# A change to a kernel

A Trainium2 kernel in raw Bass. Each change is traced through the code before it is run; then its result is given, and at the end why.

## The inputs

From the reference program:

~~~python
kernel_name = 'mk_vit_tower_d2_tok_img1024_r4_b74220'
~~~

The reference program's inputs, by name, type and shape:

~~~text
x: float32 [16, 3, 96, 96]
L0_tok_W1: float32 [768, 256]
L0_tok_b1: float32 [256]
L0_tok_W2: float32 [256, 256]
L0_tok_b2: float32 [256]
L0_attn_qkv_w: float32 [256, 768]
L0_attn_qkv_b: float32 [768]
L0_attn_out_w: float32 [256, 256]
L0_attn_out_b: float32 [256]
L0_attn_w1: float32 [256, 1024]
L0_attn_b1: float32 [1024]
L0_attn_w2: float32 [1024, 256]
L0_attn_b2: float32 [256]
L0_attn_g1: float32 [256]
L0_attn_be1: float32 [256]
L0_attn_g2: float32 [256]
L0_attn_be2: float32 [256]
L0_ffn_shared_up: float32 [2, 128, 256]
L0_ffn_shared_down: float32 [2, 256, 128]
L0_ffn_routed_up: float32 [16, 128, 256]
L0_ffn_routed_down: float32 [16, 256, 128]
L0_ffn_router_w: float32 [16, 256]
L1_attn_Wq: float32 [256, 256]
L1_attn_bq: float32 [256]
L1_attn_Wk: float32 [256, 256]
L1_attn_bk: float32 [256]
L1_attn_Wv: float32 [256, 256]
L1_attn_bv: float32 [256]
L1_attn_Wo: float32 [256, 256]
L1_attn_bo: float32 [256]
L1_ffn_in_proj_w: float32 [4, 768, 256]
L1_ffn_in_proj_b: float32 [4, 768]
L1_ffn_out_proj_w: float32 [4, 256, 256]
L1_ffn_out_proj_b: float32 [4, 256]
L1_ffn_ln1_w: float32 [4, 256]
L1_ffn_ln1_b: float32 [4, 256]
L1_ffn_lin1_w: float32 [4, 1024, 256]
L1_ffn_lin1_b: float32 [4, 1024]
L1_ffn_lin2_w: float32 [4, 256, 1024]
L1_ffn_lin2_b: float32 [4, 256]
L1_ffn_ln2_w: float32 [4, 256]
L1_ffn_ln2_b: float32 [4, 256]
L1_ffn_gate_w: float32 [4, 256]
L1_ffn_gate_b: float32 [4]
~~~

## The kernel

This version passes the check below. Parts that the changes do not touch are left out, as marked.

~~~python
from collections import Counter
from contextlib import ExitStack
import numpy as np
import concourse.bass as bass
from concourse import mybir
F32 = mybir.dt.float32
F32R = mybir.dt.float32r
ALU = mybir.AluOpType
ACT = mybir.ActivationFunctionType
AX = mybir.AxisListType
P = 128
D = 256
C = D // P
IMAGES = 16
TOK = 36
HALVES = 2
HI = IMAGES // HALVES
NT = HI * TOK
HD = 16
HC = P // HD
PATCH = 768
KP = PATCH // P
FF = 1024
ROUTED, SHARED, TOPK = 16, 2, 4
EXPERTS, TOP2 = 4, 2
LN_EPS = 1e-5
ATTN_EPS = 1e-6
GROUPS = [(0, 3), (3, 3), (6, 2)]
SLOTS = 3
PITCH = SLOTS * TOK
MARGIN = (SLOTS - 1) * TOK
PADDED = MARGIN + HI * PITCH
TILE = 512
RING = 5
STAGES = 2
RT = 96
RB = NT // RT
UB = 4
WB = 4
HID = 8
def bias_columns():
    names = [("tok_b1", 2), ("tok_b2", 2), ("l0_qk_b", 4), ("l0_out_b", 2), ("l0_b1", 8), ("l0_b2", 2),
             ("g1", 2), ("be1", 2), ("g2", 2), ("be2", 2), ("l1_out_b", 2)]
    for e in range(EXPERTS):
        names += [(f"e{e}_qk_b", 4), (f"e{e}_out_b", 2), (f"e{e}_b1", 8), (f"e{e}_b2", 2),
                  (f"e{e}_g1", 2), (f"e{e}_be1", 2), (f"e{e}_g2", 2), (f"e{e}_be2", 2)]
    at, out = 0, {}
    for name, n in names:
        out[name] = (at, n)
        at += n
    return out, at
TOK_TILES = (PATCH + D) * D // (P * TILE)
ATT_ALONE = 4 * D * D // (P * TILE)
BLOCK_TILES = ATT_ALONE + 2 * D * FF // (P * TILE)
MOE_TILES = SHARED + ROUTED
ATT_TILES = [TOK_TILES] + [TOK_TILES + BLOCK_TILES + MOE_TILES + ATT_ALONE + e * BLOCK_TILES for e in range(EXPERTS)]
K_MEAN = 0
K_BLOCK = K_MEAN + P
K_DELTA = K_BLOCK + PITCH
K_IDENT = K_DELTA + TOK
K_FIRST = K_IDENT + P
K_EYE8 = K_FIRST + RB * ROUTED
K_ONES = K_EYE8 + HI
K_SHAPE = K_ONES + P
def shape_constants():
    k = np.zeros((P, K_SHAPE), np.float32)
    k[:, K_MEAN:K_MEAN + P] = 1.0 / D
    r = np.arange(PITCH)
    k[:PITCH, K_BLOCK:K_BLOCK + PITCH] = r[:, None] // TOK == r[None] // TOK
    k[:PITCH, K_DELTA:K_DELTA + TOK] = r[:, None] % TOK == np.arange(TOK)[None]
    k[:, K_IDENT:K_IDENT + P] = np.eye(P)
    k[:, K_FIRST:K_FIRST + RB * ROUTED] = np.arange(RB * ROUTED) % ROUTED != 0
    k[:HI, K_EYE8:K_EYE8 + HI] = np.eye(HI)
    k[:, K_ONES:K_ONES + P] = 1.0
    return k
def build_tower(nc, patches, weights, biases, vbias, hbias, router, gate, gate_b, constants, out, mixed):
    bcol, nbias = bias_columns()
    tiles = weights.shape[1] // TILE
    with ExitStack() as ctx:
        def sb(name, shape, dt=F32):
            return ctx.enter_context(nc.sbuf_tensor(name, shape, dt))
        def sem(name):
            return ctx.enter_context(nc.semaphore(name))
        u_ring = [ctx.enter_context(nc.psum_tensor(f"u_ring{i}", [P, TILE], F32)) for i in range(UB)]
        w_ring = [ctx.enter_context(nc.psum_tensor(f"w_ring{i}", [P, TILE], F32)) for i in range(WB)]
# ... lines 86 to 100 left out
        t1 = sb("t1", [P, HALVES, C, NT])
# ... lines 102 to 122 left out
        sel_n = sb("sel_n", [RT, 4])
        sel_c = sb("sel_c", [RT, RB * ROUTED])
        top = sb("top", [RT, RB, 8])
        xm = sb("xm", [P, HALVES, C, HI])
        lg1 = sb("lg1", [HI, HALVES, 8])
        gl = sb("gl", [HI, HALVES, EXPERTS])
        ge = sb("ge", [HI, HALVES, EXPERTS])
        top1 = sb("top1", [HI, HALVES, 8])
        wx = sb("wx", [HI, HALVES, EXPERTS, HI])
        wimg = sb("wimg", [P, HALVES, EXPERTS, HI])
        with nc.sbuf_tensor("gb", [P, 2, NT], F32) as gb, \
                nc.sbuf_tensor("gth", [ROUTED, HALVES, NT], F32R) as gth, \
                nc.sbuf_tensor("gtl", [ROUTED, HALVES, NT], F32R) as gtl:
            pass
        qks = sb("qks", [P, C, 3, NT], F32R)
        with nc.sbuf_tensor("patch_raw", [P, HALVES, KP, NT], F32) as patch_raw, \
                nc.sbuf_tensor("patch_h", [P, HALVES, KP, NT], F32R) as patch_h, \
                nc.sbuf_tensor("patch_l", [P, HALVES, KP, NT], F32R) as patch_l:
            pass
        with nc.sbuf_tensor("head_products", [PITCH, 2, HD ** 3], F32) as head_products:
            pass
        qkx = sb("qkx", [P, HC, C, 3, NT], F32R)
        with nc.sbuf_tensor("av", [P, C, HC, NT], F32) as av:
            pass
        hid = sb("hid", [P, HID, 2, NT], F32R)
        k_dma = sem("k_dma")
        patch_dma = [sem(f"patch_dma{hv}") for hv in range(HALVES)]
        stage_dma = [sem(f"stage_dma{i}") for i in range(STAGES)]
        aid_dma = [sem(f"aid_dma{i}") for i in range(STAGES)]
        w_high = sem("w_high")
        w_ready = sem("w_ready")
        w_used = sem("w_used")
        k_ready = sem("k_ready")
        zeroed = sem("zeroed")
        patch_split = sem("patch_split")
        u_full, u_taken = sem("u_full"), sem("u_taken")
        d_full, d_taken = sem("d_full"), sem("d_taken")
        a_split = sem("a_split")
        norm_in = sem("norm_in")
        squared = sem("squared")
        act_out = sem("act_out")
        dve_in = sem("dve_in")
        dve_step = sem("dve_step")
        qk_split = sem("qk_split")
        pads_ready = sem("pads_ready")
        hb_dma = sem("hb_dma")
        ho_ready = sem("ho_ready")
        h_soft = sem("h_soft")
        h_mixed = sem("h_mixed")
        mixed_dma = sem("mixed_dma")
        back_dma = [sem(f"back_dma{i}") for i in range(2)]
        vb_dma = sem("vb_dma")
        qk_dma = [sem(f"qk_dma{c}") for c in range(C)]
        v_split = sem("v_split")
        v_dma = [sem(f"v_dma{c}") for c in range(C)]
        mx_ready = sem("mx_ready")
        r_ready = sem("r_ready")
        ps_ready = sem("ps_ready")
        av_dma = [[sem(f"av_dma{hv}_{c}") for c in range(C)] for hv in range(HALVES)]
        hid_ready = sem("hid_ready")
        hid_used = sem("hid_used")
        gate_ready = sem("gate_ready")
        xm_ready = sem("xm_ready")
        wx_ready = sem("wx_ready")
        out_ready = sem("out_ready")
        out_dma = sem("out_dma")
        flat = "p h c n -> p (h c n)"
        hb = xr[:].rearrange(flat)[:, 0:3 * D]
        hq = t2[0:PITCH].rearrange(flat)[:, 0:4 * D]
        hp = av[0:PITCH].rearrange("p c s n -> p (c s n)")[:, 0:HD ** 3]
        hv_p = head_products
        units = [(hv, g) for hv in range(HALVES) for g in range(len(GROUPS))]
        cube = [HD, HD, HD]
        SHARE = 6
        def value_products(u, heads):
            m, na = GROUPS[units[u][1]][1] * TOK, heads.stop - heads.start
            val = hq[0:m, D * (2 + u % 2):D * (3 + u % 2)].rearrange("p (b d) -> p d b", d=HD)
            shape = [m, na, HD, HD]
            return (hv_p[0:m, u % 2].rearrange("p (a d b) -> p a d b", a=HD, b=HD)[:, heads],
                    (h_s(u).rearrange("p (a b) -> p a b", b=HD)[:, heads].unsqueeze(2).to_broadcast(shape),
                     val.unsqueeze(1).to_broadcast(shape)))
        def h_s(u):
            return e_t[0:GROUPS[units[u][1]][1] * TOK, u % 2, 0:D]
        block = ctx.enter_context(nc.Block())
        def bc(name, i):
            return bias[:, bcol[name][0] + i:bcol[name][0] + i + 1]
        class Tally:
            def __init__(self, eng):
                self.eng, self.n = eng, Counter()
            def up(self, s, by=1):
                self.n[s.name] += by
                return s, by
            def more(self, s, by=1):
                self.n[s.name] += by
                self.eng.wait_ge(s, self.n[s.name])
            def own(self, s):
                self.eng.wait_ge(s, self.n[s.name])
            def room(self, s, used, size):
                if used >= size:
                    self.eng.wait_ge(s, used - size + 1)
        steps = [(hv, c, g) for hv in range(HALVES) for c in range(C) for g in range(len(GROUPS))]
        J, G = len(steps), len(GROUPS)
        ROUNDS = range(-2, J + 1)
        STAGE = {G - 3 + G * c: c for c in range(C)}
        PREPARE = {G - 2 + G * c: c for c in range(C)}
        N2_VAR = -1
        GATE_LOGITS = -2
        OUT_P = 2 * J // 3 + 1
        N1_VAR = OUT_P + 2
        FF_TILES = [("up", 0), ("up", 1), ("down", 0), ("up", 2), ("down", 1), ("down", 2), ("up", 3), ("down", 3)]
        LEAD, BETWEEN = 5, 3
        FF_REST = ([(1, i) for i in range(LEAD)]
                   + [(hv, i) for i in range(LEAD, len(FF_TILES)) for hv in range(HALVES)])
        FF_ORDER = [(0, i) for i in range(LEAD)] + FF_REST
        LATE = 2 * sum(way == "up" for way, _ in FF_TILES[BETWEEN:LEAD])
        made = [(hv, FF_TILES[i][1]) for hv, i in FF_ORDER if FF_TILES[i][0] == "up"]
        eaten = [(hv, FF_TILES[i][1]) for hv, i in FF_ORDER if FF_TILES[i][0] == "down"]
        aided = {blk: [i for i in range(ATT_TILES[blk] + ATT_ALONE + RING, ATT_TILES[blk] + BLOCK_TILES + RING - 1)
                       if i < tiles] for blk in range(1 + EXPERTS)}
        MOE_AHEAD, moe_tile = RING - 2, ATT_TILES[0] + BLOCK_TILES
        moe_aided = {e: moe_tile + e + MOE_AHEAD for e in range(1, MOE_TILES)}
        all_aided = list(range(STAGES)) + [i for blk in aided for i in aided[blk]] + list(moe_aided.values())
        EARLY = range(2, 1 + EXPERTS)
        def u_rounds(softmax, before, base):
            u, out = base + 2 * C + HALVES * before, {}
            for j in ROUNDS:
                if 0 <= j + 1 < J:
                    u += 1
                    out["scores", steps[j + 1][:2]] = u
                u += softmax and 0 <= j < J
                if 0 <= j - 1 < J:
                    hv, c, g = steps[j - 1]
                    u += GROUPS[g][1]
                    out[hv, c] = u
                u += 2 * (j in STAGE) + HALVES * (before and j == N2_VAR) + (j == N1_VAR)
            return out, u + 2
        norm_u, ff_u = HALVES, HALVES * FF // P
        av_full = []
        banks_u = HALVES * C + 2 * norm_u
        for blk in range(1 + EXPERTS):
            products_at, banks_u = u_rounds(blk > 0, blk > 1, banks_u)
            av_full.append(products_at)
            banks_u += ff_u
            if blk == 0:
                banks_u += norm_u + HALVES * (SHARED + 2 * ROUTED) + 2 * norm_u
        @block.gpsimd
        def _(pool):
            def load(i):
                pool.dma_start(stage[:, i % STAGES], weights[:, TILE * i:TILE * (i + 1)]
                               ).then_inc(stage_dma[i % STAGES], 16)
            t = Tally(pool)
            def expand_v(c):
                for s in range(SLOTS):
                    r = slice(TOK * s, TOK * (s + 1))
                    g = sum(ni > s for _, ni in GROUPS)
                    to, come = (ap[:, 0:g].bitcast(F32).rearrange("p g (l d) -> p (g l) d", l=2)[:, :, P * c:P * (c + 1)]
                                for ap in (vm[r, s], vs[r]))
                    pool.dma_start(to, come).then_inc(v_dma[c], 16)
            first_tile = {}
            for blk in range(1 + EXPERTS):
                first_tile[ATT_TILES[blk] + RING] = (blk, 0)
                first_tile[ATT_TILES[blk] + RING + C + 1] = (blk, 1)
            for z in (qpad, kpad):
                nc.gpsimd.memset(z[:].bitcast(F32), 0.0).then_inc(zeroed, 1)
            for i in range(tiles):
                if i == ATT_TILES[0] + 3:
                    pool.wait_ge(u_full, HALVES * C)
                    nc.gpsimd.memset(qkx[:].bitcast(F32), 0.0).then_inc(zeroed, 1)
                if i == ATT_TILES[1] - ATT_ALONE + RING:
                    for u, (hv, g) in enumerate(units):
                        m = GROUPS[g][1] * TOK
                        pool.wait_ge(h_soft, u + 1)
                        mine = HD if u < len(units) - 1 else SHARE
                        p4, args = value_products(u, slice(0, mine))
                        nc.gpsimd.tensor_tensor(p4, *args, ALU.mult).then_inc(h_mixed, 1)
                        if mine == HD:
                            pool.wait_ge(h_mixed, 2 * u + 1)
                            nc.gpsimd.tensor_tensor(p4[..., 0:HD // 2], p4[..., 0:HD // 2], p4[..., HD // 2:],
                                                    ALU.add).then_inc(h_mixed, 1)
                    pool.wait_ge(ho_ready, len(units))
                    nc.gpsimd.memset(qkx[:].bitcast(F32).rearrange("p s c i n -> p (s c i n)")[:, 0:2 * HD ** 3], 0.0
                                     ).then_inc(zeroed, 1)
                if i in first_tile:
                    blk, part = first_tile[i]
                    if part == 0:
                        t.more(v_split)
                        for c in range(C):
                            expand_v(c)
                        t.more(v_split)
                        pool.wait_ge(u_taken, av_full[blk][0, 0])
                        expand_v(0)
                    else:
                        pool.wait_ge(u_taken, av_full[blk][0, 1])
                        expand_v(1)
                raw = stage[:, i % STAGES]
                if i in all_aided:
                    t.more(w_high)
                else:
                    t.more(stage_dma[i % STAGES], 16)
                    if i >= RING:
                        pool.wait_ge(w_used, i - RING + 1)
                    nc.gpsimd.tensor_copy(wh[:, i % RING], raw).then_inc(w_ready, 1)
                    pool.wait_ge(w_ready, 2 * i + 1)
                nc.gpsimd.tensor_tensor(wl[:, i % RING], raw, wh[:, i % RING].bitcast(F32),
                                        ALU.subtract).then_inc(w_ready, 1 + (i in all_aided))
                if i + STAGES < tiles and i + STAGES not in all_aided:
                    pool.wait_ge(w_ready, 2 * (i + 1))
                    load(i + STAGES)
        @block.sync
        def _(sp):
            t = Tally(sp)
            for i in range(STAGES):
                sp.dma_start(stage[:, i], weights[:, TILE * i:TILE * (i + 1)]).then_inc(aid_dma[i], 16)
            sp.dma_start(patch_raw[:, 0], patches[0]).then_inc(patch_dma[0], 16)
            for dst, src in ((kshape, constants), (bias, biases), (rt_raw, router), (gt, gate)):
                sp.dma_start(dst[:], src).then_inc(k_dma, 16)
            sp.dma_start(gtb[:], gate_b.partition_broadcast(P)).then_inc(k_dma, 16)
            sp.dma_start(patch_raw[:, 1], patches[1]).then_inc(patch_dma[1], 16)
            sp.dma_start(vb[:, 0], vbias[0].partition_broadcast(P)).then_inc(vb_dma, 16)
            for n in range(1 + EXPERTS):
# ... lines 343 to 357 left out
                def extract(blk, hv, c):
                    sp.wait_ge(u_taken, av_full[blk][hv, c])
                    for s in range(HC):
                        r = slice(HD * s, HD * (s + 1))
                        sp.dma_start(t1[r, hv, c], av[r, c, s]).then_inc(av_dma[hv][c], 16)
                if n == 1:
                    sp.wait_ge(zeroed, 4)
                def expand(c, scored=None):
                    t.more(qk_split)
                    if scored:
                        sp.wait_ge(u_taken, scored)
                    for s in range(HC):
                        r = slice(HD * s, HD * (s + 1))
                        sp.dma_start(qkx[r, s, c].bitcast(F32), qks[r, c].bitcast(F32)).then_inc(qk_dma[c], 16)
# ... lines 372 to 382 left out
                for i in aided[n] + (list(moe_aided.values()) if n == 0 else []):
                    if n + 1 in EARLY and i == aided[n][-1]:
                        expand(0)
                    sp.wait_ge(w_ready, 2 * (i - STAGES + 1))
# ... lines 387 to 393 left out
        def _(pe):
            t = Tally(pe)
            n = Counter()
            def u_bank():
                t.room(u_taken, n["u"], UB)
                n["u"] += 1
                return u_ring[(n["u"] - 1) % UB]
            def d_bank():
                t.room(d_taken, n["d"], WB)
                n["d"] += 1
                return w_ring[(n["d"] - 1) % WB]
            def product(o, lhs, rhs, start, stop):
                first = nc.tensor.matmul(o, lhs[0], rhs[0], start=start, stop=False)
                second = nc.tensor.matmul(o, lhs[0], rhs[1], start=False, stop=False)
                if n["tiles_done"]:
                    first.then_inc(w_used, n["tiles_done"])
                    n["tiles_done"] = 0
                if n["hid_done"]:
                    second.then_inc(hid_used, n["hid_done"])
                    n["hid_done"] = 0
                return nc.tensor.matmul(o, lhs[1], rhs[0], start=False, stop=stop)
            def tile(i):
                pe.wait_ge(w_ready, 2 * (n["tile"] + i + 1))
                return (n["tile"] + i) % RING
            def done(k):
                n["tile"] += k
                n["tiles_done"] += k
            def w(s, col, width=P):
                return wh[:, s, col:col + width], wl[:, s, col:col + width]
            def a(hv, k, cols=slice(0, NT)):
                return ah[:, hv, k, cols], al[:, hv, k, cols]
            def feature_mean(o, src, full):
                for k in range(C):
                    last = nc.tensor.matmul(o[:, 0:NT], kshape[:, K_MEAN:K_MEAN + P], src[:, k],
                                            start=(k == 0), stop=(k == C - 1))
                last.then_inc(full, 1)
            def mean(src, hv, added=None):
                if added:
                    pe.wait_ge(d_taken, added)
                else:
                    t.more(norm_in)
                feature_mean(d_bank(), src[:, hv], d_full)
            def variance(hv):
                t.more(squared)
                feature_mean(u_bank(), t2[:, hv], u_full)
            def norms(src, residual):
                ends = [n["d"] - C * (HALVES - 1 - hv) if residual else None for hv in range(HALVES)]
                for hv in range(HALVES):
                    mean(src, hv, ends[hv])
                for hv in range(HALVES):
                    variance(hv)
            def linear2(hv, s, bank, full):
                for m in range(2):
                    o = bank()[:, 0:NT]
                    for k in range(C):
                        last = product(o, w(s, P * (2 * m + k)), a(hv, k), k == 0, k == C - 1)
                    last.then_inc(full, 1)
                return last
            def prepare(hv, c, with_v=True, with_qk=True, ahead=0):
                if with_qk:
                    if c == 0:
                        t.more(a_split)
                    for i in range(2):
# ... lines 457 to 459 left out
                        last.then_inc(u_full, 1)
                if c == 0 and with_v:
                    s = tile(2)
                    for i0, ni in GROUPS:
# ... lines 464 to 468 left out
            def image_logits():
                t.more(xm_ready)
                for hv in range(HALVES):
                    o = d_bank()[0:HI, 0:EXPERTS]
                    for k in range(C):
                        last = nc.tensor.matmul(o, xm[:, hv, k], gt[:, EXPERTS * k:EXPERTS * (k + 1)],
                                                start=(k == 0), stop=(k == C - 1))
                    last.then_inc(d_full, 1)
            def spread_gates():
                t.more(wx_ready)
                for hv in range(HALVES):
                    nc.tensor.matmul(d_bank()[:, 0:EXPERTS * HI], kshape[0:HI, K_ONES:K_ONES + P],
                                     wx[:, hv].rearrange("i e j -> i (e j)"), start=True, stop=True).then_inc(d_full, 1)
            def attention(blk):
                softmax, before = blk > 0, blk > 1
                first, xr_before = n["tile"], n["d"]
                scores = {}
                def out_proj(hv):
                    t.more(a_split)
                    n["tile"] = first + 3
                    linear2(hv, tile(0), d_bank, d_full)
                    n["tile"] = first
                    return n["d"]
                def images(step):
                    hv, c, g = step
                    i0, ni = GROUPS[g]
                    for i in range(ni):
                        at = PITCH * (i0 + i) + MARGIN - TOK * i
                        yield (slice(at, at + ni * TOK), slice(TOK * (i0 + i), TOK * (i0 + i + 1)),
                               i == 0, i == ni - 1)
# ... lines 499 to 507 left out
                for j in ROUNDS:
                    if j + 2 < J:
                        hv, c, g = steps[j + 2]
                        r = slice(0, GROUPS[g][1] * TOK)
                        if g == 0 and softmax:
                            t.more(pads_ready)
                            t.more(qk_dma[c], 16 * HC)
                        if softmax:
                            o = d_bank()[r, 0:HC * TOK]
                            for padded, own, start, stop in images(steps[j + 2]):
                                last = nc.tensor.matmul(o, qpad[:, c, padded], qkx[:, :, c, 2, own], start=start, stop=stop)
                            last.then_inc(d_full, 1)
                    if 0 <= j + 1 < J:
                        hv, c, g = steps[j + 1]
                        r = slice(0, GROUPS[g][1] * TOK)
                        if g == 0 and not softmax:
                            t.more(pads_ready)
                            t.more(qk_dma[c], 16 * HC)
                        o = u_bank()[r, 0:HC * TOK]
                        for padded, own, start, stop in images(steps[j + 1]):
                            last = product(o, (kpad[:, 0, c, padded], kpad[:, 1, c, padded]),
                                           (qkx[:, :, c, 0, own], qkx[:, :, c, 1, own]), start, stop and not softmax)
                        if softmax:
                            t.more(mx_ready)
                            last = nc.tensor.matmul(o, block_w[r, r], mx[r, (j + 1) % 2], start=False, stop=True)
                        last.then_inc(u_full, 1)
                        scores[j + 1] = n["u"]
                    if 0 <= j < J:
                        r = slice(0, GROUPS[steps[j][2]][1] * TOK)
                        pe.wait_ge(u_taken, scores[j])
                        o = (u_bank() if softmax else d_bank())[r, 0:HC * TOK]
                        nc.tensor.matmul(o, kshape[r, K_BLOCK:K_BLOCK + r.stop], e_t[r, j % 2], start=True, stop=True
                                         ).then_inc(u_full if softmax else d_full, 1)
                    if 0 <= j - 1 < J:
                        hv, c, g = steps[j - 1]
# ... lines 543 to 547 left out
                        for i in range(ni):
                            o = u_bank()[:, 0:HC * TOK]
                            product(o, (vm[r, i, g, P * c:P * (c + 1)], vm[r, i, g, D + P * c:D + P * (c + 1)]),
                                    (eh[r, (j - 1) % 3], el[r, (j - 1) % 3]), True, True
                                    ).then_inc(u_full, 1)
                    if j in STAGE:
                        prepare(1, STAGE[j], with_v=False)
                    if j in PREPARE:
                        prepare(1, PREPARE[j], with_qk=False)
                        if PREPARE[j] == C - 1:
                            n["tiles_done"] += 3
                    if before and j == N2_VAR:
                        for hv in range(HALVES):
                            variance(hv)
                    if blk == 1 and j == GATE_LOGITS:
                        image_logits()
                    if blk == 1 and j == GATE_LOGITS + 2:
                        spread_gates()
                    if j == OUT_P:
# ... lines 567 to 591 left out
                for hv, i in FF_REST:
                    if (hv, i) == (0, len(FF_TILES) - 1) and blk + 1 in EARLY:
                        prepare(0, 0, with_v=False, ahead=len(FF_TILES))
                    ff(hv, i)
                end()
            def feed_forward():
                acc, before = {}, t.n[hid_ready.name]
                slots = {pair: 2 * k for k, pair in enumerate(made)}
                def fold(hv):
                    acc[hv] = [d_bank() for _ in range(C)]
                def tile_products(hv, i):
# ... lines 603 to 606 left out
                    else:
                        for b in range(2):
                            block = slots[hv, p] + b
                            pe.wait_ge(hid_ready, before + block + 1)
                            for m in range(C):
                                last = product(acc[hv][m][:, 0:NT], w(s, P * (2 * b + m)),
                                               (hid[:, block % HID, 0], hid[:, block % HID, 1]),
                                               p == 0 and b == 0, p == len(FF_TILES) // 2 - 1 and b == 1)
                                if p == len(FF_TILES) // 2 - 1 and b == 1:
                                    last.then_inc(d_full, 1)
                            n["hid_done"] += 1
                    if hv == HALVES - 1:
                        n["tiles_done"] += 1
                def end():
                    n["tile"] += len(FF_TILES)
                    n["hid"] += 2 * len(made)
                    t.up(hid_ready, 2 * len(made))
                return tile_products, fold, end
            def back(u):
                if u >= 0:
                    m = GROUPS[units[u][1]][1] * TOK
                    t.more(back_dma[u % 2], 16)
                    for c in range(C):
                        nc.tensor.transpose(d_bank()[:, 0:m], rs[0:m, u % 2, P * c:P * (c + 1)],
                                            kshape[0:m, K_IDENT:K_IDENT + m]).then_inc(d_full, 1)
# ... lines 632 to 671 left out
            E = SHARED + ROUTED
            for e in range(E + 1):
                if e < E:
                    s = tile(1 if e else 0)
                    for hv in range(HALVES):
# ... lines 677 to 680 left out
                        if e >= SHARED:
                            if e == SHARED and hv == 0:
                                pe.wait_ge(d_taken, gates)
                            r = e - SHARED
# ... lines 685 to 727 left out
        def _(act):
            t = Tally(act)
            n = Counter()
            def bank():
                t.more(u_full)
                n["u"] += 1
                return u_ring[(n["u"] - 1) % UB]
            def rsqrt(hv):
                o = bank()[:, 0:NT]
                nc.scalar.activation(rstd[:, hv], o, ACT.Ln, bias=eps_t[:, 0:1]).then_inc(*t.up(u_taken))
                t.own(u_taken)
                nc.scalar.activation(rstd[:, hv], rstd[:, hv], ACT.Exp, scale=-0.5).then_inc(*t.up(r_ready))
            def squares(hv, mean_taken=d_taken, _one=1):
                t.more(dve_in)
                for c, s in enumerate((mean_taken, squared)):
                    nc.scalar.activation(t2[:, hv, c], t1[:, hv, c], ACT.Square).then_inc(s, 1)
            def affine(hv, g, b):
                t.more(dve_in)
                for c in range(C):
                    last = nc.scalar.activation(ah[:, hv, c], t2[:, hv, c], ACT.Identity,
                                                scale=bc(g, c), bias=bc(b, c))
                last.then_inc(*t.up(act_out))
            def norms(g=None, b=None):
                for hv in range(HALVES):
                    squares(hv)
                for hv in range(HALVES):
                    rsqrt(hv)
                if g:
                    for hv in range(HALVES):
                        affine(hv, g, b)
            def round_tile(i):
                t.more(aid_dma[i % STAGES], 16)
                if i >= RING:
                    act.wait_ge(w_used, i - RING + 1)
                nc.scalar.activation(wh[:, i % RING], stage[:, i % STAGES], ACT.Copy).then_inc(w_high, 1)
            def attention(blk, qk_bias, norm1, before, f, b1):
                softmax = blk > 0
                def prepare(hv, c, qk_bias=qk_bias):
                    for i, dst in ((0, t1), (1, t2)):
                        o = bank()[:, 0:NT]
                        nc.scalar.activation(dst[:, hv, c], o, ACT.Identity, bias=bc(qk_bias, 2 * i + c)
                                             ).then_inc(*t.up(u_taken))
                    if not softmax:
                        for _m in range(2):
                            t.more(dve_in)
                            nc.scalar.activation(xr[:, hv, c], xr[:, hv, c], ACT.Exp).then_inc(*t.up(act_out))
# ... lines 774 to 783 left out
                for j in ROUNDS:
                    if j == N1_VAR:
                        squares(0)
                    if 0 <= j + 1 < J:
# ... lines 788 to 790 left out
                        n["e"] += 1
                        score_f, sc = (ACT.Exp, HD ** -0.5) if softmax else (ACT.Identity, 1.0)
                        nc.scalar.activation(e_t[r, (j + 1) % 2], o, score_f, scale=sc).then_inc(*t.up(u_taken))
                    if softmax and 0 <= j < J:
                        r = slice(0, GROUPS[steps[j][2]][1] * TOK)
                        o = bank()[r, 0:HC * TOK]
# ... lines 797 to 800 left out
                    if 0 <= j - 1 < J:
# ... lines 802 to 807 left out
                        for i in range(ni):
                            o = bank()[:, 0:HC * TOK].rearrange("p (s q) -> p s q", q=TOK)
                            at = TOK * (i0 + i)
                            nc.scalar.activation(av[:, c, :, at:at + TOK], o, ACT.Copy
                                                 ).then_inc(*t.up(u_taken))
                    if blk == 1 and j == GATE_LOGITS + 1:
                        for hv in range(HALVES):
                            t.more(dve_in)
                            nc.scalar.activation(ge[:, hv], gl[:, hv], ACT.Exp).then_inc(*t.up(act_out))
                    if j in STAGE:
                        prepare(1, STAGE[j])
                    if before and j == N2_VAR:
                        for hv in range(HALVES):
                            rsqrt(hv)
# ... lines 822 to 825 left out
                def hiddens(k):
                    for _ in range(k):
                        hidden(f, todo.pop(0))
# ... lines 829 to 832 left out
                hiddens(LATE)
                if not softmax:
                    nc.scalar.preload_act_table_set("natural_log_exp_and_others")
                rsqrt(1)
# ... lines 837 to 847 left out
            def hidden(f, b):
                o = bank()[:, 0:NT]
                t.room(hid_ready, n["hf"], 2)
                nc.scalar.activation(hf[:, n["hf"] % 2], o, f, **({"bias": b} if b is not None else {})
                                     ).then_inc(*t.up(u_taken))
                n["hf"] += 1
# ... lines 854 to 888 left out
        def _(dve):
# ... lines 890 to 892 left out
            def step(ins):
                ins.then_inc(*t.up(dve_step))
                t.own(dve_step)
            def tell(ins, s):
                ins.then_inc(*t.up(s))
                t.own(s)
            def banks(k=1):
                n["u"] += k
            def taken():
                n["u"] += 1
                dve.wait_ge(u_taken, n["u"])
            def bank():
                t.more(d_full)
                n["d"] += 1
                return w_ring[(n["d"] - 1) % WB]
            def take(ins):
                ins.then_inc(*t.up(d_taken))
                t.own(d_taken)
            def split(src, hv):
                step(v.tensor_copy(ah[:, hv], src))
                tell(v.tensor_tensor(al[:, hv], src, ah[:, hv].bitcast(F32), ALU.subtract), a_split)
            def affine(dst, hv, g, b):
                for c in range(C):
                    step(v.tensor_scalar(dst[:, hv, c], t2[:, hv, c], bc(g, c), bc(b, c), ALU.mult, ALU.add))
            def low(src, hv, g, b):
                affine(src, hv, g, b)
                t.more(act_out)
                tell(v.tensor_tensor(al[:, hv], src[:, hv], ah[:, hv].bitcast(F32), ALU.subtract), a_split)
            def center(src, hv, from_u=False):
                if from_u:
                    n["u"] += 1
                    dve.wait_ge(u_full, n["u"])
                    o = u_ring[(n["u"] - 1) % UB][:, 0:NT]
                else:
                    o = bank()[:, 0:NT]
                    t.up(d_taken)
                tell(v.tensor_tensor(t1[:, hv], src[:, hv], o.unsqueeze(1).to_broadcast([P, C, NT]), ALU.subtract),
                     dve_in)
            def normal(dst, hv, s=None):
                t.more(r_ready)
                ins = v.tensor_tensor(dst[:, hv], t1[:, hv], rstd[:, hv].unsqueeze(1).to_broadcast([P, C, NT]), ALU.mult)
                if s is not None:
                    tell(ins, s)
                else:
                    step(ins)
            def norms(src, dst, g=None, b=None, last=False, then=None):
                for hv in range(HALVES):
                    center(src, hv)
                banks(HALVES)
                for hv in range(HALVES):
                    normal(t2 if g else dst, hv, then if last or not g else dve_in)
                if g:
                    for hv in range(HALVES):
                        (affine if last else low)(dst, hv, g, b)
            def residual(dst, src, b, halves=range(HALVES)):
                for hv in halves:
                    for c in range(C):
                        o = bank()[:, 0:NT]
                        if b:
                            take(v.scalar_tensor_tensor(dst[:, hv, c], o, bc(b, c), src[:, hv, c], ALU.add, ALU.add))
                        else:
                            take(v.tensor_tensor(dst[:, hv, c], o, src[:, hv, c], ALU.add))
            def gated(e, hv):
                for c in range(C):
                    step(v.tensor_tensor(by_image(rstd[:])[:, c], by_image(xr[:, hv])[:, c],
                                         wimg[:, hv, e].unsqueeze(2).to_broadcast([P, HI, TOK]), ALU.mult))
                last = v.tensor_tensor(h[:, hv], h[:, hv], rstd[:], ALU.add)
                if e == EXPERTS - 1:
                    tell(last, out_ready)
                else:
                    step(last)
            def images(ap):
                return ap[:, :, MARGIN:PADDED].rearrange("p c (i w) -> p c i w", w=PITCH)[:, :, :, 0:TOK]
            def by_image(ap):
                return ap.rearrange("p c (i q) -> p c i q", q=TOK)
            def image_gates(stage):
                for hv in range(HALVES):
                    if stage == 0:
                        step(v.tensor_reduce(xm[:, hv], by_image(x[:, hv]), AX.X, ALU.add))
                        ins = v.tensor_scalar(xm[:, hv], xm[:, hv], 1.0 / TOK, None, ALU.mult)
                        if hv:
                            tell(ins, xm_ready)
                        else:
                            step(ins)
                    if stage == 1:
                        step(v.memset(lg1[:, hv], -3e38))
                        take(v.tensor_tensor(lg1[:, hv, 0:EXPERTS], bank()[0:HI, 0:EXPERTS], gtb[0:HI], ALU.add))
                        step(v.max(top1[:, hv], lg1[:, hv]))
                        tell(v.tensor_scalar(gl[:, hv], lg1[:, hv, 0:EXPERTS], top1[:, hv, 0:1], None, ALU.subtract),
                             dve_in)
                    if stage == 2:
                        t.more(act_out)
                        ex, total = ge[:, hv], sel_n[0:HI, 0:1]
                        step(v.tensor_reduce(total, ex, AX.X, ALU.add))
                        step(v.reciprocal(total, total))
                        step(v.tensor_scalar(ex, ex, total, None, ALU.mult))
                        keep = select(lg1[:, hv, 0:EXPERTS], top1[:, hv:hv + 1, TOP2 - 1:TOP2],
                                      kshape[0:HI, K_FIRST:K_FIRST + EXPERTS], TOP2, HI, 1, EXPERTS,
                                      sm[0:HI, 0:2 * EXPERTS].rearrange("p (a n) -> p a n", a=2))
                        step(v.tensor_tensor(keep, keep, ex, ALU.mult))
                        ins = v.tensor_tensor(wx[:, hv], keep.unsqueeze(2).to_broadcast([HI, EXPERTS, HI]),
                                              kshape[0:HI, K_EYE8:K_EYE8 + HI].unsqueeze(1)
                                              .to_broadcast([HI, EXPERTS, HI]), ALU.mult)
                        if hv:
                            tell(ins, wx_ready)
                        else:
                            step(ins)
                    if stage == 3:
                        o = bank()[:, 0:EXPERTS * HI].rearrange("p (e i) -> p e i", i=HI)
                        take(v.tensor_copy(wimg[:, hv], o))
            def attention(softmax, src, blk, res, out_b, norm_dst, norm1):
                before = blk > 1
                def prepare(hv, c, with_v=True, with_qk=True):
                    if with_qk:
                        stage_qk(hv, c)
                        pad_qk(hv, c)
                    if with_v and c == 0:
                        prepare_v(hv)
                def stage_qk(hv, c):
                    banks(2)
                    dve.wait_ge(u_taken, n["u"])
                    q, k, ex = t1[:, hv, c], t2[:, hv, c], xr[:, hv, c]
                    if not softmax:
                        for m in (q, k):
                            tell(v.tensor_scalar(ex, m, 0.0, None, ALU.min), dve_in)
                            t.more(act_out)
                            step(v.scalar_tensor_tensor(m, m, 0.0, ex, ALU.max, ALU.add))
                    if n["att", c]:
                        dve.wait_ge(qk_dma[c], 16 * HC * n["att", c])
                    n["att", c] += 1
                    step(v.tensor_copy(qks[:, c, 0], q))
                    step(v.tensor_copy(qks[:, c, 2], k))
                    tell(v.tensor_tensor(qks[:, c, 1], q, qks[:, c, 0].bitcast(F32), ALU.subtract), qk_split)
                def pad_qk(hv, c):
                    q, k = t1[:, hv, c], t2[:, hv, c]
                    row = lambda ap: ap.rearrange("p (i q) -> p i q", q=TOK)
                    v.tensor_copy(images(kpad[:, 0])[:, c], row(k))
                    ins = v.tensor_tensor(images(kpad[:, 1])[:, c], row(k), row(qks[:, c, 2].bitcast(F32)), ALU.subtract)
                    if softmax:
                        ins = v.tensor_copy(images(qpad)[:, c], row(q))
                    tell(ins, pads_ready)
                def prepare_v(hv):
                    dve.wait_ge(vb_dma, 16 * (blk + 1))
                    for d in range(C):
                        if n["vs"]:
                            dve.wait_ge(v_dma[d], 16 * SLOTS * n["vs"])
                    n["vs"] += 1
                    for g, (i0, ni) in enumerate(GROUPS):
                        r = slice(0, ni * TOK)
                        o = bank()[r, 0:D]
                        take(v.tensor_tensor(vf[r], o, vb[r, blk % 2], ALU.add))
                        step(v.tensor_copy(vs[r, g, 0:D], vf[r]))
                        last = v.tensor_tensor(vs[r, g, D:2 * D], vf[r], vs[r, g, 0:D].bitcast(F32), ALU.subtract)
                        if g < len(GROUPS) - 1:
                            step(last)
                    tell(last, v_split)
                def own_products(hv):
                    for c in range(C):
                        t.more(av_dma[hv][c], 16 * HC)
                    split(t1[:, hv], hv)
                if softmax and blk not in EARLY:
                    split(src[:, 0], 0)
                if blk not in EARLY:
                    prepare(0, 0)
                prepare(0, 1)
                if before:
                    for hv in range(HALVES):
                        center(xr, hv, from_u=True)
                if blk in EARLY:
                    prepare(0, 0, with_qk=False)
                for j in ROUNDS:
                    if blk == 1 and 0 <= j - GATE_LOGITS < 4:
                        image_gates(j - GATE_LOGITS)
                    if before and j == N2_VAR + 1:
                        for hv in range(HALVES):
                            normal(t2, hv)
                            affine(xr, hv, f"e{blk - 2}_g2", f"e{blk - 2}_be2")
                    if before and j == N2_VAR + 2:
                        for hv in range(HALVES):
                            gated(blk - 2, hv)
                    if j == OUT_P:
                        own_products(0)
                    if j == OUT_P + 1:
                        residual(xr, res, out_b, [0])
                    if j == N1_VAR:
                        center(xr, 0)
                    if j == N1_VAR + 1:
                        normal(t2, 0, dve_in)
                    if softmax and j + 2 < J:
                        m = GROUPS[steps[j + 2][2]][1] * TOK
                        lim = shift[0:m, j % 2]
                        o = bank()[0:m, 0:HC * TOK].rearrange("p (s k) -> p s k", k=TOK)
                        v.tensor_reduce(lim, o, AX.X, ALU.max, negate=True).then_inc(*t.up(d_taken))
                    banks(0 <= j + 1 < J)
                    scores_u = n["u"]
                    if 0 <= j < J:
                        r = slice(0, GROUPS[steps[j][2]][1] * TOK)
                        i = j % 2
                        if softmax:
                            banks()
                            t.more(r_ready)
                        else:
                            o = bank()[r, 0:HC * TOK]
                            take(v.tensor_scalar(rs[r, i], o, ATTN_EPS, None, ALU.max))
                            step(v.reciprocal(rs[r, i], rs[r, i]))
                        v.tensor_tensor(e_t[r, i], e_t[r, i], rs[r, i], ALU.mult).then_inc(*t.up(dve_step))
                    if softmax and j + 2 < J:
                        t.own(d_taken)
                        v.tensor_tensor(mx[0:m, j % 2],
                                        kshape[0:m, K_DELTA:K_DELTA + TOK].unsqueeze(1).to_broadcast([m, HC, TOK]),
                                        lim.unsqueeze(2).to_broadcast([m, HC, TOK]), ALU.mult
                                        ).then_inc(*t.up(mx_ready))
                    if 0 <= j < J:
                        t.own(dve_step)
                        step(v.tensor_copy(eh[r, j % 3], e_t[r, i]))
                        tell(v.tensor_tensor(el[r, j % 3], e_t[r, i], eh[r, j % 3].bitcast(F32), ALU.subtract), ps_ready)
                    if 0 <= j - 1 < J:
                        banks(GROUPS[steps[j - 1][2]][1])
                    if j in STAGE:
                        if softmax and STAGE[j] == 0:
                            split(src[:, 1], 1)
                        stage_qk(1, STAGE[j])
                    if j in PREPARE:
                        dve.wait_ge(u_taken, scores_u)
                        pad_qk(1, PREPARE[j])
                        prepare(1, PREPARE[j], with_qk=False)
                    if before and j == N2_VAR:
                        banks(HALVES)
                    if j == N1_VAR:
                        banks()
                low(norm_dst, 0, *norm1)
                first, blocks = n["hid"], iter(range(2 * len(made)))
                def hiddens(k):
                    for _ in range(k):
                        b = next(blocks)
                        used = first - 1 if b < HID else first + 2 * eaten.index(made[(b - HID) // 2]) + b % 2
                        hidden(False, b % HID, used)
                dve.wait_ge(av_dma[1][0], t.n[av_dma[1][0].name] + 16 * HC)
                hiddens(4)
                own_products(1)
                residual(xr, res, out_b, [1])
                center(xr, 1, from_u=True)
                hiddens(LATE)
                banks()
                normal(t2, 1, dve_in)
                low(norm_dst, 1, *norm1)
                hiddens(2 * len(made) - 6 - LATE)
                if blk + 1 in EARLY:
                    split(src[:, 0], 0)
                hiddens(2)
                if blk + 1 in EARLY:
                    prepare(0, 0, with_v=False)
            def hidden(by_gate, slot=None, used=None):
                taken()
                i = n["hid"] % 2
                if by_gate:
                    taken()
                    step(v.tensor_tensor(hf[:, i], hf[:, i], gb[:, n["gb"] % 2], ALU.mult))
                    n["gb"] += 1
                if slot is None:
                    slot, used = n["hid"] % HID, n["hid"] - HID
                if used >= 0:
                    dve.wait_ge(hid_used, used + 1)
                n["hid"] += 1
                step(v.tensor_copy(hid[:, slot, 0], hf[:, i]))
                tell(v.tensor_tensor(hid[:, slot, 1], hf[:, i], hid[:, slot, 0].bitcast(F32), ALU.subtract), hid_ready)
            def select(values, least, first, count, m, nb, ne, work):
                view = values.rearrange("p (b e) -> p b e", e=ne)
                lim = least.to_broadcast([m, nb, ne])
                w3 = [work[:, i].rearrange("p (b e) -> p b e", e=ne) for i in range(2)]
                step(v.tensor_tensor(w3[0], view, lim, ALU.is_gt))
                step(v.tensor_tensor(w3[1], view, lim, ALU.is_equal))
                step(v.tensor_reduce(sel_n[0:m, 0:nb], w3[0], AX.X, ALU.add))
                step(v.tensor_tensor_scan(sel_c[0:m, 0:nb * ne], first, work[:, 1], 0.0, ALU.mult, ALU.add))
                c3 = sel_c[0:m, 0:nb * ne].rearrange("p (b e) -> p b e", e=ne)
                step(v.tensor_tensor(c3, c3, sel_n[0:m, 0:nb].unsqueeze(2).to_broadcast([m, nb, ne]), ALU.add))
                step(v.scalar_tensor_tensor(work[:, 1], sel_c[0:m, 0:nb * ne], float(count), work[:, 1],
                                            ALU.is_le, ALU.mult))
                step(v.tensor_tensor(work[:, 0], work[:, 0], work[:, 1], ALU.add))
                return work[:, 0]
            def mixed_out(u):
                m = GROUPS[units[u][1]][1] * TOK
                n["groups"] += 1
                if n["groups"] > 1:
                    dve.wait_ge(mixed_dma, 16 * n["images"])
                n["images"] += GROUPS[units[u][1]][1]
                left = HD // 2
                if u == len(units) - 1:
                    left = HD
                    p4, args = value_products(u, slice(SHARE, HD))
                    step(v.tensor_tensor(p4, *args, ALU.mult))
                dve.wait_ge(h_mixed, 2 * (u + 1) - (left == HD))
                tell(v.tensor_reduce(vf[0:m].rearrange("p (a d) -> p a d", d=HD),
                                     hv_p[0:m, u % 2].rearrange("p (a d b) -> p a d b", a=HD, b=HD)[..., 0:left],
                                     AX.X, ALU.add), ho_ready)
            def over_heads(u):
                m = GROUPS[units[u][1]][1] * TOK
                own = [0, D, D * (2 + u % 2)]
                if u >= 2:
                    dve.wait_ge(h_mixed, 2 * (u - 2) + 1)
                for i, at in enumerate(own):
                    take(v.tensor_tensor(hq[0:m, at:at + D], bank()[0:m, 0:D], hb[0:m, D * i:D * (i + 1)], ALU.add))
                q, k = (hq[0:m, D * i:D * (i + 1)].rearrange("p (a d) -> p a d", d=HD) for i in range(2))
                p4 = hp[0:m].rearrange("p (a b d) -> p a b d", a=HD, b=HD)
                s3 = h_s(u).rearrange("p (a b) -> p a b", b=HD)
                lim = shift[0:m].rearrange("p i s -> p (i s)")
                step(v.tensor_tensor(p4, q.unsqueeze(2).to_broadcast([m] + cube),
                                     k.unsqueeze(1).to_broadcast([m] + cube), ALU.mult))
                step(v.tensor_reduce(s3, p4, AX.X, ALU.add))
                step(v.tensor_reduce(lim, s3, AX.X, ALU.max))
                tell(v.tensor_tensor(s3, s3, lim.unsqueeze(2).to_broadcast([m, HD, HD]), ALU.subtract), dve_in)
                if u >= 2:
                    mixed_out(u - 2)
                t.more(act_out)
                step(v.tensor_reduce(lim, s3, AX.X, ALU.add))
                step(v.reciprocal(lim, lim))
                tell(v.tensor_tensor(s3, s3, lim.unsqueeze(2).to_broadcast([m, HD, HD]), ALU.mult), h_soft)
            def heads_back(u):
                if u >= 0:
                    hv, g = units[u]
                    i0, ni = GROUPS[g]
                    for c in range(C):
                        take(v.tensor_copy(t1[:, hv, c, TOK * i0:TOK * (i0 + ni)], bank()[:, 0:ni * TOK]))
            def split_patches(hv):
                dve.wait_ge(patch_dma[hv], 16)
                step(v.tensor_copy(patch_h[:, hv], patch_raw[:, hv]))
                tell(v.tensor_tensor(patch_l[:, hv], patch_raw[:, hv], patch_h[:, hv].bitcast(F32), ALU.subtract),
                     patch_split)
# ... lines 1221 to 1229 left out
            for hv in range(HALVES):
                banks(C)
                dve.wait_ge(u_taken, n["u"])
                split(t1[:, hv], hv)
            for hv in range(HALVES):
                for c in range(C):
# ... lines 1236 to 1244 left out
            for hv in range(HALVES):
                split(x[:, hv], hv)
            for hv in range(HALVES):
                o = bank()[0:RT, 0:RB * ROUTED]
# ... lines 1249 to 1272 left out
            for hv in range(HALVES):
                split(x[:, hv], hv)
            dve.wait_ge(hb_dma, 16)
            for u in range(len(units)):
# ... lines 1277 to 1282 left out
            for hv in range(HALVES):
                split(t1[:, hv], hv)
            residual(h, h, "l1_out_b")
            norms(h, x)
# ... lines 1287 to 1293 left out
def blocks(w, order):
    k, m = w.shape[0] // P, w.shape[1] // P
    b = w.reshape(k, P, m, P)
    return b.transpose((1, 2, 0, 3) if order == "mk" else (1, 0, 2, 3)).reshape(P, -1)
def expert_pairs(w1, w2):
    a, b = blocks(w1, "mk"), blocks(w2, "km")
    order = [(a, 0), (a, 1), (b, 0), (a, 2), (b, 1), (b, 2), (a, 3), (b, 3)]
    return [m[:, TILE * p:TILE * (p + 1)] for m, p in order]
def attention_weights(wq, wk, wv, wo):
    return [blocks(wq, "mk"), blocks(wk, "mk"), blocks(wv, "km"), blocks(wo, "mk")]
def kernel(**inputs):
# ... lines 1305 to 1349 left out
    args = [nc.dram_tensor(k, v.shape, mybir.dt.from_np(v.dtype), kind="ExternalInput").ap()
            for k, v in arrays.items()]
    out = nc.dram_tensor("out", (HALVES, P, C, NT), F32, kind="ExternalOutput").ap()
    mixed = nc.dram_tensor("mixed", (IMAGES, HD, TOK, HD), F32, kind="Internal").ap()
# ... lines 1354 to 1357 left out
def blocks_narrow(w):
    return w.reshape(C, P, -1).transpose(1, 0, 2).reshape(P, -1)
~~~

## The check

Each version is built for the chip and then run in the instruction-level simulator with its race detector on. The run must end, and the outputs must be finite and agree with the reference within bounds. A version can fail by a data race, a semaphore race, a deadlock, NaN or inf, wrong values, a read of memory that it has not written, or a refusal by the build. The simulator fills memory that was never written with NaN and refuses most reads of bytes that still belong to an earlier tile. The race detector takes semaphore waits and drains, with what follows from them, as order. Queue order serves between TensorE's matmuls and transposes, except in the row-tile case below; on another engine it does not order a compute instruction's write after an earlier compute instruction's read, whatever the distance. It also counts as data races, when nothing orders them, two engines on one PSUM bank and 32-partition quadrant, reads included; two matmuls from different row tiles of one tiling mode into one bank and quadrant; and two Pool instructions in which different Q7 cores both read or both write the same 16 partitions, the cores being counted from each operand's start partition. A wait on an engine's compute instruction covers its earlier compute instructions. Most reads of SBUF or PSUM bytes last written under another tensor's name are refused, padding included.

## Change 1, to the kernel above

~~~diff
--- before.py
+++ after.py
@@ -225,6 +225,7 @@
         ROUNDS = range(-2, J + 1)
         STAGE = {G - 3 + G * c: c for c in range(C)}
         PREPARE = {G - 2 + G * c: c for c in range(C)}
+        X_SPLIT = -1
         N2_VAR = -1
         GATE_LOGITS = -2
         OUT_P = 2 * J // 3 + 1
@@ -1063,6 +1064,8 @@
                 for j in ROUNDS:
                     if blk == 1 and 0 <= j - GATE_LOGITS < 4:
                         image_gates(j - GATE_LOGITS)
+                    if softmax and j == X_SPLIT:
+                        split(src[:, 1], 1)
                     if before and j == N2_VAR + 1:
                         for hv in range(HALVES):
                             normal(t2, hv)
@@ -1109,8 +1112,6 @@
                     if 0 <= j - 1 < J:
                         banks(GROUPS[steps[j - 1][2]][1])
                     if j in STAGE:
-                        if softmax and STAGE[j] == 0:
-                            split(src[:, 1], 1)
                         stage_qk(1, STAGE[j])
                     if j in PREPARE:
                         dve.wait_ge(u_taken, scores_u)
~~~

### Trace

1. The hunks.
   - Hunk 1 adds the constant `X_SPLIT = -1`.
   - Hunk 2 adds, on the Vector queue, `if softmax and j == X_SPLIT: split(src[:, 1], 1)`, placed after `image_gates` and before the N2_VAR+1 work. It reads `src[:, 1]`, writes `ah[:, 1]` and `al[:, 1]`, and raises `dve_step` and `a_split`.
   - Hunk 3 removes the same split from `j in STAGE` with `STAGE[j] == 0`.

2. Loop numbers. G = 3, C = 2, J = 12. ROUNDS is -2..12. `STAGE = {0: 0, 3: 1}`, `PREPARE = {1: 0, 4: 1}`, OUT_P = 9, N1_VAR = 11. The split moves from late in round 0 to the top of round -1, for blk 1 to 4.

3. Does `src[:, 1]` hold its final value at round -1? For softmax blocks src is apparently x: the gate reads `x[:, hv]`, and `norms(h, x)` writes x before the experts. Inside an expert, writes go to xr, t1, t2, h, rstd, norm_dst and other buffers, but not to x. The call lines that name src are left out. In round -1 and round 0 the Vector queue writes xr through `affine(xr, hv, ...)` at N2_VAR+1 = 0 and h through `gated` at j = 1; at the old place, `affine(xr...)` in round 0 preceded the split. If src were xr the value would change. Yet `split(src[:, 0], 0)` for EARLY blocks is issued at the end of the previous block, before the N2 normalisation of that block's xr, so src cannot be the pending xr. The source is stable.

4. Who still reads `ah[:, 1]`, `al[:, 1]` at round -1? Those hold the previous block's norm1 output for half 1, written by `low(norm_dst, 1, ...)`, with ah coming from the Scalar `affine`. TensorE reads them in the up tiles of half 1, the last being ("up", 3), FF index 6. The down tiles read hid instead. The Vector queue in the previous block calls `hiddens(...)`, whose `taken()` waits on u_taken for every hidden, including (1, 3). That Scalar read follows u_full from the last matmul, which follows all earlier TensorE work. All 16 hidden blocks are consumed before the block ends, so these reads are closed before round -1 of blk 2 to 4.

5. For blk 1, the preceding use is `split(x...)` in the head section, whose consumers end in d_full; then `split(t1[:, hv], hv)`, `residual(h, h, "l1_out_b")` and `norms(h, x)`. The residual waits for the d banks of half 1, hence for the out-projection matmuls reading `ah[:, 1]`. That closes it.

6. Do reads of `ah[:, 1]` occur between the new and old places? In TensorE's order, `prepare(1, 0, with_v=False)` at j = 0 is the first half 1 consumer. The preparations before the loop use half 0. `out_proj(0)` at OUT_P uses `ah[:, 0]`. None needs the old half 1 content.

7. Does the a_split count shift meaning? TensorE's `t.more(a_split)` for the q/k preparation comes in `prepare(hv, c)` when c == 0 and with_qk. Vector order before: split(half 0), split(half 1) in round 0, own_products(0) at j = 9, low(0), own_products(1), low(1). The moved split keeps its rank: no other a_split increment lies between the head of round -1 and the end of round 0, since `gated`, `image_gates`, `normal` and plain `affine` do not tell a_split. The increments also stay on one queue in order, each followed by `t.own`.

8. Could TensorE consume that increment too soon through another wait? With EARLY blocks, half 0's q/k preparation waits in the previous block (`prepare(0, 0, with_v=False, ahead=...)`). The v part for half 0 reads ah half 0 with no new wait shown. Half 1's wait then takes the next count. Its order is unchanged.

9. Does the split itself wait for something that produces a cycle? `split` waits only on dve_step and a_split from itself. Nothing else blocks it.

10. Removed waits. `step` in the old split waited for dve_step, and `tell` for a_split, ahead of `stage_qk(1, 0)`. What did these cover there? `stage_qk` has its own wait `u_taken >= n["u"]`, and writes qks after `qk_dma`, plus q/k from the Scalar engine. Its qks write in round 0 follows earlier Vector reads of qks in `pad_qk(0, 0)`, closed by `pads_ready`. For blk 1 to 4 the last Vector instruction before it is the ps_ready `tell`, which completes everything earlier.

11. Does the Scalar engine rely on the old split's position? Scalar `prepare(1, 0)` overwrites `t1[:, 1, 0]` and `t2[:, 1, 0]` after u_full from TensorE's prepare(1, 0), which waits for a_split. Previously that a_split came after round 0's Vector work: `normal(t2, 1)` reading `t1[:, 1]`, and `affine(xr, 1, ...)` reading `t2[:, 1]`. Is that order still guaranteed now? For blk 2 to 4, TensorE at j = 0 before STAGE has issued scores step 1 (needing mx_ready) and the sum of e_t, and before that scores step 0 at j = -1. Vector mx for step 1 is issued in round -1 (step j+2), before N2_VAR+1 = 0. At j = 0, TensorE's d_bank for step 2 needs d_taken counts of past rounds only; scores step 1 needs the second mx, from round -1. So nothing TensorE awaits covers Vector's round 0 start.

12. Other links: Scalar order. Scalar runs `prepare(1, 0)` at j = 0 before its N2 `rsqrt` at -1? No, rsqrt runs at j = -1, earlier. Then Vector's `normal(t2, hv)` waits r_ready, reads `t1[:, 1]`, and Scalar at j = 0 handles scores 1, the sums bank and its rs work (partly left out), then writes `t1[:, 1, 0]`. Scalar's printed waits there are u_full; e_t[r, 1] for step 1 needs only older readers. Vector must run two normals and four affines (each [128, 288] or twice that) meanwhile. No semaphore orders Vector's t1/t2 reads before those Scalar writes on the printed lines.

13. For blk 1, `before` is false, so this does not arise. For blk 2 onward, Scalar writing t1 half 1 races with `normal(t2, 1)` reading it, and writing t2 half 1 races with `affine(xr, 1, ...)`. The a_split after them was the order, and now it precedes them.

14. Weighing: operands, a_split counts and ah/al reuse hold. The lost order on t1/t2 half 1 is the fault, met at blk 2; left-out Scalar lines in round 0 could restore a wait, but none is printed. Forecast: a data race.

Verdict before the run: it fails with a data race (chance of passing: 13 in 100).

### Result

The version failed with a data race.

~~~text
RaceCondition: Single-core race (core 0)
WRITE(t1) without proper synchronization with prior op READ(t1) which is DVE instruction #686, but this WRITE is only synchronized with DVE instructions through #682.
Prior Instruction I-9365 : DVE TensorTensor wait:S[r_ready]>=28 out=[dt.float32@t2_set+576:[[1152, 128], [1, 576]]] in=[dt.float32@t1_set+576:[[1152, 128], [1, 576]], dt.float32@rstd_set+288:[[576, 128], [0, 2], [1, 288]]] op=AluOpType.mult  update:S[dve_step]++1
Current Instruction I-6837 : ACT Activation wait:S[u_full]>=248 out=[dt.float32@t1_set+576:[[1152, 128], [1, 288]]] in=[dt.float32@u_ring3_set:[[512, 128], [1, 288]], dt.float32@bias_set+54:[[126, 128], [1, 1]], 1, 0] func=ActivationFunctionType.Identity  update:S[u_taken]++1
~~~

## Trying a fix

Steps 11 to 13 found it: I-6837 is Scalar `prepare(1, 0)` writing `t1` from +576, and #686 (I-9365) is `normal(t2, 1)` reading it. Order reaches only #682. For `before` blocks the repair must put `a_split` after `affine(xr, 1, ...)`, protecting `t2` too.

~~~diff
--- before.py
+++ after.py
@@ -1065,10 +1065,10 @@
                     if blk == 1 and 0 <= j - GATE_LOGITS < 4:
                         image_gates(j - GATE_LOGITS)
-                    if softmax and j == X_SPLIT:
-                        split(src[:, 1], 1)
                     if before and j == N2_VAR + 1:
                         for hv in range(HALVES):
                             normal(t2, hv)
                             affine(xr, hv, f"e{blk - 2}_g2", f"e{blk - 2}_be2")
+                    if softmax and j == X_SPLIT + before:
+                        split(src[:, 1], 1)
                     if before and j == N2_VAR + 2:
                         for hv in range(HALVES):
~~~

Block 1 still splits in round -1. Blocks 2 to 4 split at the head of round 0, right after both affines and still ahead of the old place. TensorE's wait on `a_split` then covers every read of `t1` and `t2`, and `u_full` carries that to Scalar. The rank of each `a_split` increment is unchanged, and no wait is added. The remaining risk is an order in left-out Scalar lines that only the old late split gave. Chance of passing: 91 in 100.

The patched version passed the check.

The pass confirms that the lost Vector-to-Scalar order was the fault. The patch cures it for blocks 2 to 4 and adds no wait, though it was not run on a chip. Those blocks give up about a round of the earlier split. "must put `a_split` after" is too strong: a separate wait in Scalar would also do. "covers every read" holds for the N2 reads of half 1. The feared order in left-out Scalar lines was a guess.

## Why change 1 failed

The deciding rule, that a write needs a wait covering an earlier read on another engine, comes from the check. The old split's place after the N2 lines protected both buffers before the change, through `a_split` and then `u_full`. The Trainium skill's architecture page says engines run in parallel and synchronise only through semaphores, so a chip is exposed too. Whether Scalar overtakes there was not run.

The trace in hindsight. Steps 11 to 13 decided it, and they hold. The result settles step 14's doubt whether left-out Scalar lines restore a wait: for `t1` they do not. Step 3 rests on left-out call lines for what `src` is. It also lists `gated` among the writes of rounds -1 and 0, though `gated` runs in round 1; nothing turns on that. The `t2` conflict of step 13 was not reported; the patched version closes it too, since in blocks 2 to 4 its split follows both `affine` calls.

To carry over. When moving an instruction that raises a semaphore to an earlier place on its queue, list the reads and writes that the increment covered and now no longer follows. Then check that some wait still orders each of those reads before a later write of the same bytes on another engine, and each of those writes before a later read or write of them there.
